# A change to a kernel

A Trainium2 kernel in raw Bass. Each change is traced through the code before it is run; then its result is given, and at the end why.

## The inputs

The reference program's inputs, by name, type and shape:

~~~text
L0_attn_x: float32 [4, 256, 256]
L0_attn_q_kernel: float32 [16, 256, 128]
L0_attn_kv_kernel: float32 [2, 8, 256, 128]
L0_attn_out_kernel: float32 [16, 128, 256]
L0_attn_q_norm_scale: float32 [128]
L0_attn_k_norm_scale: float32 [128]
L0_ffn_w_gate: float32 [256, 1024]
L0_ffn_w_up: float32 [256, 1024]
L0_ffn_w_down: float32 [1024, 256]
L1_attn_W_K: float32 [16, 128, 256]
L1_attn_W_Q: float32 [16, 128, 256]
L1_attn_W_V: float32 [16, 128, 256]
L1_attn_W_O: float32 [256, 2048]
L1_ffn_W1: float32 [1024, 256]
L1_ffn_W2: float32 [256, 1024]
L1_ffn_W3: float32 [1024, 256]
~~~

## The kernel

This version passes the check below. Parts that the changes do not touch are left out, as marked.

~~~python
from contextlib import ExitStack
import concourse.bass as bass
from concourse import mybir
F32 = mybir.dt.float32
F32R = mybir.dt.float32r
BF16 = mybir.dt.bfloat16
ALU = mybir.AluOpType
ACT = mybir.ActivationFunctionType
AX_X = mybir.AxisListType.X
P = 128
D = 256
NC = D // P
TOK = 1024
TILES = TOK // P
DH = 128
PAIRS = 8
UNITS = 8 * PAIRS
HID = 1024
LN_EPS = 1e-5
RMS_EPS = 1e-6
ATTN_SCALE = 0.08838834764831845
ROPE_BASE = 10000.0
LOW = -3.0e38
MASKED = -1.0e30
WA = (1024, 1536)
WA_FFN = 2048
# ... lines 27 to 32 stand in the diff
    return it is not None or 0 <= c < UNITS
def need(eng, sem, it, c, per=1):
    if it is not None:
        eng.wait_ge(sem, it * (LOOP_STEP * per // 1) + c)
    elif c > 0:
        eng.wait_ge(sem, c)
def need_pairs(eng, sem, it, c, per_pair):
    if it is not None:
        eng.wait_ge(sem, it * (2 * per_pair) + c)
    elif c > 0:
        eng.wait_ge(sem, c)
def build(nc, x_in, wa, wax, wb, wdown0, w2t, consts, scales, out):
    with ExitStack() as ctx:
        def sb(name, shape, dt=F32):
            return ctx.enter_context(nc.sbuf_tensor(name, shape, dt))
        def sem(name):
            return ctx.enter_context(nc.semaphore(name))
        bank = [ctx.enter_context(nc.psum_tensor(f"bank{i}", [P, 512], F32)) for i in range(8)]
        S_BANK, PJ_BANK, TQ_BANK, PT_BANK, O_BANK, OP_BANK = 0, 2, 4, 5, 6, 7
# ... lines 52 to 54 left out
        raw_a = sb("raw_a", [P, 2, 1536])
        raw_b = sb("raw_b", [P, 2, WB_FFN])
        a_w = [[sb(f"a_{part}{s}", [P, WA_FFN], F32R) for part in ("hi", "lo")] for s in range(2)]
        b_w = [[sb(f"b_{part}{s}", [P, WB_FFN], F32R) for part in ("hi", "lo")] for s in range(2)]
# ... lines 59 to 64 left out
        rowmax = sb("rowmax", [P, 2, 2])
        negmax = sb("negmax", [P, 2, 2])
        rowsum = sb("rowsum", [P, 4, 2])
        rinv = sb("rinv", [P, 4, 2])
        squares = sb("squares", [P, 384])
        sumsq = sb("sumsq", [P, 2, 3])
        meansq = sb("meansq", [P, 2, 3])
        rms_r = sb("rms_r", [P, TILES, 3])
        rot_a = sb("rot_a", [P, 2, 384])
        rot_b = sb("rot_b", [P, 2, 384])
        cos_t = sb("cos_t", [P, 2, 3, DH])
        sin_t = sb("sin_t", [P, 2, 3, DH])
# ... lines 77 to 85 stand in the diff
        ln_stats = sb("ln_stats", [P, 2, 6])
        ln_mv = sb("ln_mv", [P, TILES, 2])
        ln_ve = sb("ln_ve", [P, TILES])
        ln_r = sb("ln_r", [P, TILES])
        gate = sb("gate", [P, 2, 512])
# ... lines 91 to 103 stand in the diff
                 "proj", "vproj", "qkev", "vev", "sq", "ss", "ms", "rp", "rot", "radd", "roped", "tq", "tqev",
                 "a0hi", "a0", "ahi", "a", "bhi", "b")
        at = [{n: sem(f"L{L}_{n}") for n in names} for L in range(2)]
        raw_as = [[sem(f"L{L}_raw_a{s}") for s in range(2)] for L in range(2)]
        raw_bs = [[sem(f"L{L}_raw_b{s}") for s in range(2)] for L in range(2)]
        fnames = ("whi", "w", "gate", "up", "silu", "h", "abs", "cmp", "hs", "hi", "lo", "down", "xadd")
        ff = [{n: sem(f"F{f}_{n}") for n in fnames} for f in range(2)]
        s_bf, s_w2hi, s_w2lo, s_hadmm, s_hadev = (sem(n) for n in ("butterfly", "w2_hi_made", "w2_lo_made", "had_product", "w2_made"))
        s_out = sem("stored")
        def ffn_pieces(f):
            rest, main = WA_FFN - WA[f], WA[f]
# ... lines 115 to 119 left out
        pieces = [ffn_pieces(f) for f in range(2)]
        def pieces_until(f, last):
            return max(i + 1 for i, p in enumerate(pieces[f]) if p[0] == last)
        def ln_dve_stats(dve, st, t):
            i = 8 * st + t
            nc.vector.bn_stats(ln_stats[:, t % 2, :], x[:, t, :]).then_inc(ln["stats"], 1)
            dve.wait_ge(ln["stats"], i + 1)
            nc.vector.bn_aggr(ln_mv[:, t, :], ln_stats[:, t % 2, :]).then_inc(ln["mv"], 1)
            dve.wait_ge(ln["mv"], i + 1)
            nc.vector.tensor_scalar(ln_ve[:, t:t + 1], ln_mv[:, t, 1:2], LN_EPS, None, ALU.add).then_inc(ln["ve"], 1)
        def ln_pool(pool, st, t):
            i = 8 * st + t
            pool.wait_ge(ln["ve"], i + 1)
            nc.gpsimd.tensor_tensor(ln_r[:, t:t + 1], ln_ve[:, t:t + 1], neg_half[:, 0:1], ALU.pow).then_inc(ln["r"], 1)
        def ln_dve_scale(dve, st, t):
            i = 8 * st + t
            dve.wait_ge(ln["r"], i + 1)
            if i >= 4:
                dve.wait_ge(ln["turned"], i - 3)
            nc.vector.tensor_scalar(xn[:, t % 4, :], x[:, t, :], ln_mv[:, t, 0:1], ln_r[:, t:t + 1],
                                    ALU.subtract, ALU.mult).then_inc(ln["xn"], 1)
        def ln_pe(pe, st, t, bk):
            i = 8 * st + t
            pe.wait_ge(ln["xn"], i + 1)
            for c in range(NC):
                mm = pe.transpose(bank[bk][:, c * P:(c + 1) * P], xn[:, t % 4, c * P:(c + 1) * P], ident)
            mm.then_inc(ln["turned"], 1)
        def ln_act(act, st, t, bk):
            i = 8 * st + t
            act.wait_ge(ln["turned"], i + 1)
            src = bank[bk][:, 0:D].rearrange("p (c t) -> p c t", c=NC)
            nc.scalar.copy(xT[0][:, :, t * P:(t + 1) * P], src).then_inc(ln["hi"], 1)
        def ln_dve_lo(dve, st, t, bk):
            i = 8 * st + t
            dve.wait_ge(ln["hi"], i + 1)
            src = bank[bk][:, 0:D].rearrange("p (c t) -> p c t", c=NC)
            nc.vector.tensor_tensor(xT[1][:, :, t * P:(t + 1) * P], src, xT[0][:, :, t * P:(t + 1) * P].bitcast(F32),
                                    ALU.subtract).then_inc(ln["lo"], 1)
        def pe_slot(pe, L, it, c):
# ... lines 159 to 175 left out
            if live(it, m):
# ... lines 177 to 181 left out
                for i, (h, (l, r)) in enumerate([(h, p) for h in range(2) for p in PASSES]):
                    mm = pe.matmul(bank[OP_BANK][:, 0:D], enc[l][:, h, t * P:(t + 1) * P],
# ... lines 184 to 186 left out
            if live(it, m):
# ... lines 188 to 197 left out
                if L == 0:
                    need(pe, s["rot"], it, m - 1)
                    for i, (g, (l, r)) in enumerate([(g, p) for g in range(NC) for p in PASSES]):
                        mm = pe.matmul(ps[:, :], xT[l][:, g, t * P:(t + 1) * P], a_w[slot][r][:, g * 512:(g + 1) * 512],
                                       start=i == 0, stop=i == 5)
                else:
                    half, w = t // 4, t % 4
                    need(pe, s["qkev"], it, m - 1)
                    for i, (g, (l, r)) in enumerate([(g, p) for g in range(NC) for p in PASSES]):
                        mm = pe.matmul(ps[:, :], a_w[slot][l][:, g * 768 + w * P:g * 768 + (w + 1) * P],
                                       xT[r][:, g, half * 512:(half + 1) * 512], start=i == 0, stop=i == 5)
                mm.then_inc(s["proj"], 1)
            if L == 1:
                m = c + 5
                if live(it, m):
# ... lines 213 to 216 left out
                    for i, (g, (l, r)) in enumerate([(g, p) for g in range(NC) for p in PASSES]):
                        mm = pe.matmul(bank[TQ_BANK][:, 0:D], xT[l][:, g, t * P:(t + 1) * P],
# ... lines 219 to 292 left out
        def dve_slot(dve, L, it, c):
# ... lines 294 to 306 left out
                nc.vector.tensor_tensor(x[:, t, :], bank[OP_BANK][:, 0:D], x[:, t, :], ALU.add).then_inc(s["opadd"], 1)
# ... lines 308 to 313 left out
            if live(it, m):
                w = m % 8
                need(dve, s["ehi"], it, m + 1)
                dst = slice((w // 2) * D, (w // 2 + 1) * D)
# ... lines 318 to 359 left out
        def split(hi, lo, src, eng, s_hi, wait, s_lo):
            nc.gpsimd.tensor_tensor(hi, src, zero[:, 0:1].broadcast_to(list(src.shape)), ALU.add).then_inc(s_hi, 1)
            wait()
            nc.gpsimd.tensor_tensor(lo, src, hi.bitcast(F32), ALU.subtract).then_inc(s_lo, 1)
        def pool_slot(pool, L, it, c):
# ... lines 365 to 380 left out
            if (it is not None or 0 <= m < 64) and m % 2 == 0:
                pair, part = m // 8 + 1, m % 8 // 2
                w, slot = WA[L] // 4, pair % 2
                if part == 0:
# ... lines 385 to 388 left out
                    if L == 1 and it is None and pair == 1:
                        pool.wait_ge(ff[0]["up"], 16)
                cs = slice(part * w, (part + 1) * w)
# ... lines 392 to 395 left out
            if (it is not None or -8 <= m < 56) and m % 2 == 0:
                pair, part = m // 8 + 1, m % 8 // 2
                w, slot = WB // 4, pair % 2
                if part == 0:
                    need_pairs(pool, raw_bs[L][slot], it, 16 * (pair // 2 + 1), 8)
                    need(pool, s["op"], it, 8 * (pair - 1))
                    if L == 1 and it is None and pair == 0:
                        pool.wait_ge(ff[0]["down"], 12)
                    if L == 1 and it is None and pair == 1:
                        pool.wait_ge(ff[0]["down"], 16)
                cs = slice(part * w, (part + 1) * w)
# ... lines 407 to 421 stand in the diff
            base = 16 * f + 8
            for j in range(4):
                i = 4 * k + j
                r = i % 3
                if j == 0:
                    pe.wait_ge(ln["lo"], base + 4 * (th + 1))
                    if k < 2:
                        if k == 0:
                            pe.wait_ge(L["a"], 32)
                        pe.wait_ge(s["w"], pieces_until(f, "x0" if t == 0 else "x1"))
                if i >= 3:
                    pe.wait_ge(s["silu"], i - 2)
                    pe.wait_ge(s["h"], i - 2)
                elif i == 0:
                    pe.wait_ge(L["max"], 2 * UNITS)
                elif i == 1:
# ... lines 438 to 444 stand in the diff
                        c0 = g * HID + up * 512 + j * P
# ... lines 446 to 451 stand in the diff
            for tt in range(4):
                d = 4 * k + tt
                if tt == 0:
                    pe.wait_ge(s["hi"], 4 * k + 4)
# ... lines 456 to 540 stand in the diff
            dve.wait_ge(s["silu"], i + 1)
            dve.wait_ge(s["up"], i + 1)
            if i == 0:
                dve.wait_ge(at[f]["scores"], UNITS)
            if k >= 2:
                dve.wait_ge(s["hi"], 4 * k - 4)
# ... lines 547 to 552 stand in the diff
            dve.wait_ge(s["down"], d + 1)
            nc.vector.tensor_tensor(x[:, t, :], bank[6 + d % 2][:, 0:D], x[:, t, :], ALU.add).then_inc(s["xadd"], 1)
            if f == 0 and k % 2 == 1:
                dve.wait_ge(s["xadd"], d + 1)
# ... lines 557 to 617 stand in the diff
            if ring == "a":
                pool.wait_ge(raw_as[f][slot], 16 * (load // 2 + 1))
                if what == "a9":
                    pool.wait_ge(L["proj"], UNITS)
                    if f == 1:
                        pool.wait_ge(L["vproj"], UNITS)
                source, dst = raw_a[:, slot, src:src + 512], a_w[slot]
            else:
                pool.wait_ge(L["op"], UNITS - 8 * (1 - slot))
                if f == 0:
                    pool.wait_ge(raw_bs[0][slot], 16 * (load // 2 + 1))
                    source = raw_b[:, slot, src:src + 512]
                else:
                    pool.wait_ge(s_hadev, 4)
                    a = 4 * slot + src // D
                    source = w2_a[:, a:a + 2, :].rearrange("p a d -> p (a d)")
                dst = b_w[slot]
# ... lines 635 to 646 stand in the diff
            for j in range(4):
                pool.wait_ge(s["hi"], 4 * k + j + 1)
                pool.wait_ge(s["down"], 4 * k) if k else pool.wait_ge(at[0]["op"], UNITS)
# ... lines 650 to 662 stand in the diff
                    slot = pair % 2
                    if L == 1 and it is None and pair < 2:
                        sp.wait_ge(ff[0]["w"], pieces_until(0, f"x{pair}"))
                        sp.wait_ge(ff[0]["w"], pieces_until(0, f"b{pair}"))
                    if it is None and pair == 2:
                        sp.wait_ge(s["a0"], 1 if L == 0 else 4)
                    else:
                        need_pairs(sp, s["a"], it, 4 * (pair - 2), 4)
                    n = pair if it is None else it * 2 + pair
                    if not (L == 0 and it is None and pair == 0):
                        sp.dma_start(raw_a[:, slot, 0:WA[L]], wa[L][n]).then_inc(raw_as[L][slot], 16)
                    if it is not None or pair < PAIRS:
                        need_pairs(sp, s["b"], it, 4 * (pair - 1), 4)
                        sp.dma_start(raw_b[:, slot, 0:WB], wb[L][n]).then_inc(raw_bs[L][slot], 16)
                for pair in range(4):
                    load(None, pair)
# ... lines 679 to 684 stand in the diff
                sp.wait_ge(s["a"], 32)
                sp.dma_start(raw_a[:, 0, 0:rest], wax[L][0]).then_inc(raw_as[L][0], 16)
                if L == 0:
                    for h in range(2):
                        sp.wait_ge(s["b"], 28 + 4 * h)
                        sp.dma_start(raw_b[:, h, :], wdown0[h]).then_inc(raw_bs[0][h], 16)
                sp.wait_ge(ff[L]["w"], pieces_until(L, "a9"))
                sp.dma_start(raw_a[:, 1, 0:rest], wax[L][1]).then_inc(raw_as[L][1], 16)
            o_v = out.rearrange("(t p) d -> p t d", p=P)
            sp.wait_ge(ff[1]["xadd"], 8)
            sp.dma_start(o_v[:, 0:4, :], x[:, 0:4, :]).then_inc(s_out, 16)
            for t in range(4, 8):
                sp.wait_ge(ff[1]["xadd"], 8 + t + 1)
                sp.dma_start(o_v[:, t, :], x[:, t, :]).then_inc(s_out, 16)
            sp.wait_ge(s_out, 5 * 16)
        @block.gpsimd
        def _(pool):
            nc.gpsimd.memset(zero[:, :], 0.0).then_inc(s_zero, 1)
# ... lines 703 to 831 stand in the diff
    had = np.ones((1, 1), np.float32)
    while had.shape[0] < P:
        had = np.block([[had, had], [had, -had]])
    past, window = i[None, :] <= i[:, None], i[None, :] > i[:, None]
    low = np.float32(MASKED)
    tri = np.where(past, np.float32(0), low)
    win = np.where(window, np.float32(0), low)
    mask0 = np.concatenate([tri, win, tri], 1)
    mask1 = np.concatenate([tri, np.zeros((P, P)), tri], 1)
    frac = np.arange(0, DH, 2, dtype=np.float32) / np.float32(DH)
    timescale = (np.float32(ROPE_BASE) ** frac).astype(np.float32)
    angle = np.arange(2 * P, dtype=np.float32)[:, None] / timescale
# ... lines 844 to 850 stand in the diff
    from concourse.bass_utils import run_bass_kernel_spmd
    a = {n: np.asarray(v) for n, v in inputs.items()}
    def rows(w):
        return w.reshape(NC, P, -1).transpose(1, 0, 2)
    q, kv = a["L0_attn_q_kernel"], a["L0_attn_kv_kernel"]
    pairs0 = [rows(np.concatenate([q[2 * p], q[2 * p + 1], kv[0, p], kv[1, p]], 1)).reshape(P, -1) for p in range(PAIRS)]
    wq, wk, wv = (a[f"L1_attn_W_{n}"].transpose(0, 2, 1) for n in "QKV")
    pairs1 = [rows(np.concatenate([wq[2 * p], wk[2 * p], wq[2 * p + 1], wk[2 * p + 1], wv[2 * p], wv[2 * p + 1]], 1))
# ... lines 859 to 869 left out
    w2t = a["L1_ffn_W2"].T.reshape(8, P, D).transpose(1, 0, 2).reshape(P, -1)
# ... lines 871 to 885 left out
~~~

## The check

Each version is built for the chip and then run in the instruction-level simulator with its race detector on. The run must end, and the outputs must be finite and agree with the reference within bounds. A version can fail by a data race, a semaphore race, a deadlock, NaN or inf, wrong values, a read of memory that it has not written, or a refusal by the build. The simulator fills memory that was never written with NaN and refuses most reads of bytes that still belong to an earlier tile.

## Change 1, to the kernel above

~~~diff
--- before.py
+++ after.py
@@ -27,6 +27,7 @@
 WB = 512
 WB_FFN = 1024
 FIRST_SLOT, LOOP_FROM, LOOP_STEP, LOOPS, LAST_SLOT = -5, 11, 16, 3, 70
+FIRST_TAIL = UNITS - 8 + 7
 HI_HI, HI_LO, LO_HI = (0, 0), (0, 1), (1, 0)
 PASSES = (HI_HI, HI_LO, LO_HI)
 def live(it, c):
@@ -77,9 +78,9 @@
         cst = sb("cst", [P, 1536])
         scl = sb("scl", [P, 4, DH])
         ident = cst[:, 0:128]
-        mask = [cst[:, 256:640], cst[:, 640:1024]]
-        cos_c = cst[:, 1024:1280].rearrange("p (i d) -> p i d", i=2)
-        sin_c = cst[:, 1280:1536].rearrange("p (i d) -> p i d", i=2)
+        mask = [cst[:, 768:1152], cst[:, 1152:1536]]
+        cos_c = cst[:, 256:512].rearrange("p (i d) -> p i d", i=2)
+        sin_c = cst[:, 512:768].rearrange("p (i d) -> p i d", i=2)
         had_r = sb("had_r", [P, P], F32R)
         zero = sb("zero", [P, 1])
         neg_half = sb("neg_half", [P, TILES])
@@ -91,13 +92,14 @@
         hid = qk[:, :, :].rearrange("p (b h) t -> p b (h t)", b=2).rearrange("p b (j t) -> p b j t", j=4)
         mag = v[:, 0, :, :].rearrange("p t d -> p (t d)").rearrange("p (j t) -> p j t", j=4)
         cmp = sb("cmp", [P, 6, 512], BF16)
-        cnt = sb("cnt", [P, 2, 512], BF16)
+        cnt = sb("cnt", [P, 4, 512], BF16)
         encf = [e[:, :, :].rearrange("p h t -> p (h t)").rearrange("p (j t) -> p j t", j=4) for e in enc]
         w2_a = sb("w2_a", [P, 8, D])
         w2_b = v[:, 1, :, :]
         w2_s = [sb("w2_hi", [P, 512], F32R), sb("w2_lo", [P, 512], F32R)]
         s_x = [sem(f"x_loaded{i}") for i in range(4)]
-        s_cst, s_scl, s_w2 = sem("consts_loaded"), sem("scales_loaded"), sem("w2_loaded")
+        s_ident, s_rope, s_mask = sem("identity_loaded"), sem("rotation_loaded"), sem("masks_loaded")
+        s_scl, s_w2 = sem("scales_loaded"), sem("w2_loaded")
         s_zero, s_half, s_tab, s_scq, s_hadr = (sem(n) for n in ("zero_set", "half_set", "tables_made", "qscale_made", "had_copied"))
         ln = {n: sem("ln_" + n) for n in ("stats", "mv", "ve", "r", "xn", "turned", "hi", "lo")}
         names = ("scores", "max", "nb", "exp", "rinv", "pnorm", "pt", "ptev", "pv", "ehi", "elo", "op", "opadd",
@@ -407,15 +409,17 @@
                 done = 4 * pair + part + 1
                 split(b_w[slot][0][:, cs], b_w[slot][1][:, cs], raw_b[:, slot, cs], pool, s["bhi"],
                       lambda: need_pairs(pool, s["bhi"], it, done, 4), s["b"])
-        def slots(eng, L, body, tail):
+        def slots(eng, L, body, head, tail):
             for c in range(FIRST_SLOT, LOOP_FROM):
                 body(eng, L, None, c)
+                if c < FIRST_SLOT + 4:
+                    head(c - FIRST_SLOT + 4)
             with eng.Fori(0, LOOPS) as it:
                 for j in range(LOOP_STEP):
                     body(eng, L, it, LOOP_FROM + j)
             for c in range(LOOP_FROM + LOOP_STEP * LOOPS, LAST_SLOT + 1):
                 body(eng, L, None, c)
-                tail(c)
+                tail(c - FIRST_TAIL)
         def pe_gate_up(pe, f, k):
             s, L = ff[f], at[f]
             th, t = k // 2, k % 2
@@ -438,7 +442,7 @@
                     pe.wait_ge(L["rot" if f == 0 else "qkev"], UNITS)
                 else:
                     pe.wait_ge(L["ptev"], UNITS)
-                    pe.wait_ge(ln["lo"], base + 8)
+                    pe.wait_ge(ln["lo"], base + 4)
                 for up in range(2):
                     ps = bank[2 * r + up]
                     for q, (g, (l, rr)) in enumerate([(g, p) for g in range(NC) for p in PASSES]):
@@ -446,6 +450,15 @@
                         mm = pe.matmul(ps[:, :], a_w[t][l][:, c0:c0 + P], xT[rr][:, g, th * 512:(th + 1) * 512],
                                        start=q == 0, stop=q == 5)
                     mm.then_inc(s["up" if up else "gate"], 1)
+                if k == 0:
+                    for tile in ((4,), (5, 6), (7,), ())[j]:
+                        if tile == 4:
+                            pe.wait_ge(L["elo"], UNITS)
+                        elif tile == 5:
+                            pe.wait_ge(L["opadd"], UNITS)
+                        else:
+                            pe.wait_ge(ln["lo"], base + tile - 1)
+                        ln_pe(pe, 2 * f + 1, tile, 6 + tile % 2)
         def pe_down(pe, f, k):
             s, L = ff[f], at[f]
             t = k % 2
@@ -456,85 +469,118 @@
                     pe.wait_ge(s["lo"], 4 * k + 4)
                     if k < 2:
                         pe.wait_ge(s["w"], pieces_until(f, f"b{t}"))
-                if d == 0:
-                    pe.wait_ge(L["elo"], UNITS)
-                    pe.wait_ge(L["opadd"], UNITS)
+                if d < 2:
+                    pe.wait_ge(ln["lo"], 16 * f + 16)
+                if f == 0 and tt == 0 and k == 2:
+                    pe.wait_ge(s_hadev, 2)
                 if d >= 2:
                     pe.wait_ge(s["xadd"], d - 1)
                 for q, (j, (l, r)) in enumerate([(j, p) for j in range(4) for p in PASSES]):
                     mm = pe.matmul(bank[6 + d % 2][:, 0:D], encf[l][:, j, tt * P:(tt + 1) * P],
                                    b_w[t][r][:, j * D:(j + 1) * D], start=q == 0, stop=q == 11)
                 mm.then_inc(s["down"], 1)
-        def pe_ln(pe, f, th):
-            for t in range(4 * th, 4 * th + 4):
-                pe.wait_ge(ff[f]["xadd"], 8 * (th + 1))
-                pe.wait_ge(ln["lo"], 8 * (2 * f + 2) + t - 1)
-                ln_pe(pe, 2 * f + 2, t, 6 + t % 2)
-        def pe_ffn(pe, f):
-            pe_gate_up(pe, f, 0)
-            pe_gate_up(pe, f, 1)
-            pe_down(pe, f, 0)
-            pe_gate_up(pe, f, 2)
-            pe_down(pe, f, 1)
-            pe_gate_up(pe, f, 3)
-            if f == 0:
-                pe_ln(pe, f, 0)
-                pe.wait_ge(s_hadr, 1)
-                pe.wait_ge(ln["lo"], 16 + 4)
-                for q in range(4):
-                    pe.wait_ge(s_w2lo, q + 1)
-                    if q >= 2:
-                        pe.wait_ge(s_hadev, q - 1)
-                    for r in range(2):
-                        mm = pe.matmul(bank[6 + q % 2][:, :], had_r[:, :], w2_s[r][:, :], start=r == 0, stop=r == 1)
-                    mm.then_inc(s_hadmm, 1)
-                pe.wait_ge(s_hadev, 4)
-            pe_down(pe, f, 2)
-            pe_down(pe, f, 3)
-            if f == 0:
-                pe_ln(pe, f, 1)
+        def pe_hadamard(pe, q):
+            pe.wait_ge(s_w2lo, q + 1)
+            pe.wait_ge(ff[0]["xadd"], (4, 8, 12, 12)[q])
+            if q:
+                pe.wait_ge(s_hadev, q)
+            for r in range(2):
+                mm = pe.matmul(bank[6][:, :], had_r[:, :], w2_s[r][:, :], start=r == 0, stop=r == 1)
+            mm.then_inc(s_hadmm, 1)
+        def pe_ffn0(pe):
+            pe_gate_up(pe, 0, 0)
+            pe_gate_up(pe, 0, 1)
+            pe_gate_up(pe, 0, 2)
+            pe_down(pe, 0, 0)
+            pe_gate_up(pe, 0, 3)
+            pe.wait_ge(s_hadr, 1)
+            pe_hadamard(pe, 0)
+            pe.wait_ge(s_hadev, 1)
+            pe_down(pe, 0, 1)
+            pe_hadamard(pe, 1)
+            pe_down(pe, 0, 2)
+            for t in range(4):
+                pe.wait_ge(ff[0]["xadd"], 12)
+                pe.wait_ge(s_hadev, 2)
+                pe.wait_ge(ln["lo"], 16 + max(t - 1, 0))
+                ln_pe(pe, 2, t, 6 + t % 2)
+            pe.wait_ge(ln["lo"], 20)
+            pe_hadamard(pe, 2)
+            pe_hadamard(pe, 3)
+            pe.wait_ge(s_hadev, 4)
+            pe_down(pe, 0, 3)
+        def pe_ffn1(pe):
+            pe_gate_up(pe, 1, 0)
+            pe_gate_up(pe, 1, 1)
+            pe_down(pe, 1, 0)
+            pe_gate_up(pe, 1, 2)
+            pe_down(pe, 1, 1)
+            pe_gate_up(pe, 1, 3)
+            pe_down(pe, 1, 2)
+            pe_down(pe, 1, 3)
         def act_silu(act, f, i):
             s = ff[f]
             act.wait_ge(s["gate"], i + 1)
             if i >= 2:
                 act.wait_ge(s["h"], i - 1)
             nc.scalar.activation(gate[:, i % 2, :], bank[2 * (i % 3)][:, :], ACT.Silu).then_inc(s["silu"], 1)
-        def act_ffn(act, f):
+        def act_ln_gate(act, f):
+            st = 2 * f + 1
+            ln_act(act, st, 4, 6)
+            act_silu(act, f, 0)
+            ln_act(act, st, 5, 7)
+            ln_act(act, st, 6, 6)
+            act_silu(act, f, 1)
+            ln_act(act, st, 7, 7)
+            act_silu(act, f, 2)
+            act_silu(act, f, 3)
+        def act_hi(act, f, k):
             s = ff[f]
-            act_silu(act, f, 0)
-            act_silu(act, f, 1)
+            if k == 0:
+                act.wait_ge(at[f]["op"], UNITS)
+            else:
+                act.wait_ge(s["down"], 4 * k)
+            for j in range(4):
+                act.wait_ge(s["hs" if f == 0 else "h"], 4 * k + j + 1)
+                nc.scalar.copy(encf[0][:, j, :], hid[:, k % 2, j, :]).then_inc(s["hi"], 1)
+        def act_hadamard(act, q):
+            act.wait_ge(s_hadmm, q + 1)
+            nc.scalar.mul(w2_a[:, 2 * q:2 * q + 2, :].rearrange("p a d -> p (a d)"), bank[6][:, :],
+                          float(HID) ** -0.5).then_inc(s_hadev, 1)
+        def act_ffn0(act):
+            s = ff[0]
+            act_ln_gate(act, 0)
             for k in range(4):
-                act_silu(act, f, 4 * k + 2)
-                act_silu(act, f, 4 * k + 3)
-                if f == 0 and k == 3:
-                    for t in range(4):
-                        ln_act(act, 2, t, 6 + t % 2)
-                    for q in range(4):
-                        act.wait_ge(s_hadmm, q + 1)
-                        nc.scalar.mul(w2_a[:, 2 * q:2 * q + 2, :].rearrange("p a d -> p (a d)"), bank[6 + q % 2][:, :],
-                                      float(HID) ** -0.5).then_inc(s_hadev, 1)
-                if f == 0:
+                if k:
                     for j in range(4):
-                        act.wait_ge(s["h"], 4 * k + j + 1)
-                        if k >= 1:
-                            act.wait_ge(s["cmp"], 6 * k)
-                        elif j == 0:
-                            act.wait_ge(at[0]["pv"], UNITS)
-                        nc.scalar.activation(mag[:, j, :], hid[:, k % 2, j, :], ACT.Abs).then_inc(s["abs"], 1)
+                        act_silu(act, 0, 4 * k + j)
+                if k == 0:
+                    act.wait_ge(at[0]["pv"], UNITS)
+                for j in range(4):
+                    act.wait_ge(s["h"], 4 * k + j + 1)
+                    if k:
+                        act.wait_ge(s["cmp"], 6 * k)
+                    nc.scalar.activation(mag[:, j, :], hid[:, k % 2, j, :], ACT.Abs).then_inc(s["abs"], 1)
+                if k == 3:
+                    act_hadamard(act, 0)
+                if k:
+                    act_hi(act, 0, k - 1)
+            act_hadamard(act, 1)
+            for t in range(4):
+                ln_act(act, 2, t, 6 + t % 2)
+            act_hadamard(act, 2)
+            act_hadamard(act, 3)
+            act_hi(act, 0, 3)
+        def act_ffn1(act):
+            act_ln_gate(act, 1)
+            for k in range(4):
+                if k:
+                    act_silu(act, 1, 4 * k + 2)
+                    act_silu(act, 1, 4 * k + 3)
                 if k < 3:
-                    act_silu(act, f, 4 * k + 4)
-                    act_silu(act, f, 4 * k + 5)
-                for j in range(4):
-                    act.wait_ge(s["hs" if f == 0 else "h"], 4 * k + j + 1)
-                    if j == 0:
-                        if k == 0:
-                            act.wait_ge(at[f]["op"], UNITS)
-                        else:
-                            act.wait_ge(s["down"], 4 * k)
-                    nc.scalar.copy(encf[0][:, j, :], hid[:, k % 2, j, :]).then_inc(s["hi"], 1)
-            if f == 0:
-                for t in range(4, 8):
-                    ln_act(act, 2, t, 6 + t % 2)
+                    act_silu(act, 1, 4 * k + 4)
+                    act_silu(act, 1, 4 * k + 5)
+                act_hi(act, 1, k)
         def dve_hidden(dve, f, i):
             s = ff[f]
             k, j = i // 4, i % 4
@@ -547,6 +593,17 @@
                 dve.wait_ge(s["lo"], 4 * k - 4)
             nc.vector.tensor_tensor(hid[:, k % 2, j, :], bank[2 * (i % 3) + 1][:, :], gate[:, i % 2, :],
                                     ALU.mult).then_inc(s["h"], 1)
+        def dve_ln_hidden(dve, f):
+            st = 2 * f + 1
+            ln_dve_scale(dve, st, 7)
+            ln_dve_lo(dve, st, 4, 6)
+            dve_hidden(dve, f, 0)
+            ln_dve_lo(dve, st, 5, 7)
+            ln_dve_lo(dve, st, 6, 6)
+            dve_hidden(dve, f, 1)
+            ln_dve_lo(dve, st, 7, 7)
+            dve_hidden(dve, f, 2)
+            dve_hidden(dve, f, 3)
         def dve_xadd(dve, f, k, tt):
             s = ff[f]
             d, t = 4 * k + tt, 4 * (k // 2) + tt
@@ -557,61 +614,72 @@
                 ln_dve_stats(dve, 2, t)
         def dve_compare(dve, k, n):
             s = ff[0]
-            a, b = ((0, 1), (0, 2), (0, 3), (1, 2), (1, 3), (2, 3))[n]
+            a, b = ((0, 1), (0, 2), (1, 2), (0, 3), (1, 3), (2, 3))[n]
             dve.wait_ge(s["abs"], 4 * k + b + 1)
             nc.vector.tensor_tensor(cmp[:, n, :], mag[:, a, :], mag[:, b, :], ALU.is_ge).then_inc(s["cmp"], 1)
-        def dve_keep(dve, k, chain):
+        s_cnt = sem("kept_counts")
+        def dve_keep(dve, k, between=()):
             s = ff[0]
-            C01, C02, C03, C12, C13, C23 = range(6)
+            C01, C02, C12, C03, C13, C23 = range(6)
             rules = ((C01, C02, C03, ALU.add, ALU.is_ge, 1.5), (C12, C13, C01, ALU.subtract, ALU.is_ge, 0.5),
                      (C02, C12, C23, ALU.subtract, ALU.is_lt, 0.5), (C03, C13, C23, ALU.add, ALU.is_lt, 1.5))
             dve.wait_ge(s["cmp"], 6 * k + 6)
-            for j, (a, b, c, op, keep, than) in enumerate(rules):
-                nc.vector.tensor_tensor(cnt[:, j % 2, :], cmp[:, a, :], cmp[:, b, :], ALU.add).then_inc(chain, 1)
-                dve.wait_ge(chain, 8 * k + 2 * j + 1)
-                nc.vector.tensor_tensor(cnt[:, j % 2, :], cnt[:, j % 2, :], cmp[:, c, :], op).then_inc(chain, 1)
-                dve.wait_ge(chain, 8 * k + 2 * j + 2)
+            for j, (a, b, _, _, _, _) in enumerate(rules):
+                nc.vector.tensor_tensor(cnt[:, j, :], cmp[:, a, :], cmp[:, b, :], ALU.add).then_inc(s_cnt, 1)
+            for j, (_, _, c, op, _, _) in enumerate(rules):
+                dve.wait_ge(s_cnt, 8 * k + j + 1)
+                nc.vector.tensor_tensor(cnt[:, j, :], cnt[:, j, :], cmp[:, c, :], op).then_inc(s_cnt, 1)
+            for j, (_, _, _, _, keep, than) in enumerate(rules):
+                dve.wait_ge(s_cnt, 8 * k + 4 + j + 1)
                 h = hid[:, k % 2, j, :]
-                nc.vector.scalar_tensor_tensor(out=h, in0=cnt[:, j % 2, :], scalar=than, in1=h, op0=keep,
+                nc.vector.scalar_tensor_tensor(out=h, in0=cnt[:, j, :], scalar=than, in1=h, op0=keep,
                                                op1=ALU.mult).then_inc(s["hs"], 1)
-        s_cnt = sem("kept_counts")
-        def dve_ln_rest(dve, th):
-            for t in range(4 * th, 4 * th + 4):
+                if between and j % 2 == 1:
+                    between[j // 2]()
+        def dve_ffn0(dve):
+            dve_ln_hidden(dve, 0)
+            for k in range(4):
+                if k:
+                    for j in range(4):
+                        dve_hidden(dve, 0, 4 * k + j)
+                for n in range(6):
+                    if k >= 2 and n in (0, 2, 3, 5):
+                        dve_xadd(dve, 0, k - 2, (0, 2, 3, 5).index(n))
+                    dve_compare(dve, k, n)
+                if k < 3:
+                    dve_keep(dve, k)
+            for t in range(4):
                 ln_dve_scale(dve, 2, t)
-            for t in range(4 * th, 4 * th + 4):
+            def two(tt):
+                dve_xadd(dve, 0, 2, tt)
+                dve_xadd(dve, 0, 2, tt + 1)
+            two(0)
+            dve_keep(dve, 3, (lambda: two(2), lambda: None))
+            for t in range(4):
                 ln_dve_lo(dve, 2, t, 6 + t % 2)
-        def dve_ffn(dve, f):
-            s = ff[f]
-            dve_hidden(dve, f, 0)
-            dve_hidden(dve, f, 1)
+            for tt in range(4):
+                dve_xadd(dve, 0, 3, tt)
+                if tt:
+                    ln_dve_scale(dve, 2, 3 + tt)
+            ln_dve_scale(dve, 2, 7)
+        def dve_ffn1(dve):
+            s = ff[1]
+            dve_ln_hidden(dve, 1)
             for k in range(4):
-                dve_hidden(dve, f, 4 * k + 2)
-                dve_hidden(dve, f, 4 * k + 3)
-                if f == 0 and k == 3:
-                    for t in range(4):
-                        ln_dve_lo(dve, 2, t, 6 + t % 2)
-                for n in range(6):
-                    if f == 0:
-                        dve_compare(dve, k, n)
-                    if n >= 2 and k >= 1:
-                        dve_xadd(dve, f, k - 1, n - 2)
-                if f == 0 and k == 2:
-                    for t in range(4):
-                        ln_dve_scale(dve, 2, t)
+                if k:
+                    dve_hidden(dve, 1, 4 * k + 2)
+                    dve_hidden(dve, 1, 4 * k + 3)
+                    for tt in range(4):
+                        dve_xadd(dve, 1, k - 1, tt)
                 if k < 3:
-                    dve_hidden(dve, f, 4 * k + 4)
-                    dve_hidden(dve, f, 4 * k + 5)
-                if f == 0:
-                    dve_keep(dve, k, s_cnt)
-                else:
-                    for j in range(4):
-                        dve.wait_ge(s["hi"], 4 * k + j + 1)
-                        nc.vector.tensor_tensor(encf[1][:, j, :], hid[:, k % 2, j, :], encf[0][:, j, :].bitcast(F32),
-                                                ALU.subtract).then_inc(s["lo"], 1)
+                    dve_hidden(dve, 1, 4 * k + 4)
+                    dve_hidden(dve, 1, 4 * k + 5)
+                for j in range(4):
+                    dve.wait_ge(s["hi"], 4 * k + j + 1)
+                    nc.vector.tensor_tensor(encf[1][:, j, :], hid[:, k % 2, j, :], encf[0][:, j, :].bitcast(F32),
+                                            ALU.subtract).then_inc(s["lo"], 1)
             for tt in range(4):
-                dve_xadd(dve, f, 3, tt)
-            if f == 0:
-                dve_ln_rest(dve, 1)
+                dve_xadd(dve, 1, 3, tt)
         def pool_piece(pool, f, n):
             what, ring, slot, col, src, load = pieces[f][n]
             s, L = ff[f], at[f]
@@ -635,12 +703,12 @@
             split(dst[0][:, col:col + 512], dst[1][:, col:col + 512], source, pool, s["whi"],
                   lambda: pool.wait_ge(s["whi"], n + 1), s["w"])
         def pool_tail(pool, f):
-            def tail(c):
-                n = c - (LOOP_FROM + LOOP_STEP * LOOPS)
+            def tail(t):
+                n = t + FIRST_TAIL - (LOOP_FROM + LOOP_STEP * LOOPS)
                 if n < 5:
                     pool_piece(pool, f, n)
-                if 7 <= c - (UNITS - 8) <= 14:
-                    ln_pool(pool, 2 * f + 1, c - (UNITS - 8) - 7)
+                if t >= 0:
+                    ln_pool(pool, 2 * f + 1, t)
             return tail
         def pool_lo(pool, k):
             s = ff[0]
@@ -650,13 +718,11 @@
                 nc.gpsimd.tensor_tensor(encf[1][:, j, :], hid[:, k % 2, j, :], encf[0][:, j, :].bitcast(F32),
                                         ALU.subtract).then_inc(s["lo"], 1)
         block = ctx.enter_context(nc.Block())
-        last_op = UNITS - 8
         @block.sync
         def _(sp):
             x_v = x_in.rearrange("(t p) d -> p t d", p=P)
             for i in range(4):
                 sp.dma_start(x[:, 2 * i:2 * i + 2, :], x_v[:, 2 * i:2 * i + 2, :]).then_inc(s_x[i], 16)
-            sp.dma_start(w2_a[:, :, :].rearrange("p a d -> p (a d)"), w2t).then_inc(s_w2, 16)
             for L in range(2):
                 s = at[L]
                 def load(it, pair):
@@ -679,6 +745,8 @@
                 with sp.Fori(0, 2) as it:
                     load(it, 4)
                     load(it, 5)
+                if L == 0:
+                    sp.dma_start(w2_a[:, :, :].rearrange("p a d -> p (a d)"), w2t).then_inc(s_w2, 16)
                 load(None, 8)
                 load(None, 9)
                 rest = WA_FFN - WA[L]
@@ -703,129 +771,133 @@
             nc.gpsimd.memset(neg_half[:, :], -0.5).then_inc(s_half, 1)
             pool.wait_ge(s_zero, 1)
             pool.wait_ge(s_half, 1)
-            pool.wait_ge(s_cst, 16)
-            for t in range(TILES):
+            for t in range(4):
                 ln_pool(pool, 0, t)
-                if t == 1:
-                    pool.wait_ge(s_scq, 1)
-                    for tab, c, sc in ((cos_t, cos_c, 0), (sin_t, sin_c, 2)):
-                        for a in range(3):
-                            nc.gpsimd.tensor_tensor(tab[:, :, a, :], c, scl[:, sc + a // 2, :].unsqueeze(1).broadcast_to([P, 2, DH]),
-                                                    ALU.mult).then_inc(s_tab, 1)
+            pool.wait_ge(s_rope, 16)
+            pool.wait_ge(s_scq, 1)
+            for tab, c, sc in ((cos_t, cos_c, 0), (sin_t, sin_c, 2)):
+                for a in range(3):
+                    nc.gpsimd.tensor_tensor(tab[:, :, a, :], c, scl[:, sc + a // 2, :].unsqueeze(1).broadcast_to([P, 2, DH]),
+                                            ALU.mult).then_inc(s_tab, 1)
+            for t in range(4, TILES):
+                ln_pool(pool, 0, t)
+            slots(pool, 0, pool_slot, lambda t: None, pool_tail(pool, 0))
+            for n in range(5, len(pieces[0])):
+                pool_piece(pool, 0, n)
+            pool.wait_ge(s_ident, 16)
             nc.gpsimd.tensor_tensor(had_r[:, :], cst[:, 128:256], zero[:, 0:1].broadcast_to([P, P]), ALU.add).then_inc(s_hadr, 1)
-            for L in range(2):
-                slots(pool, L, pool_slot, pool_tail(pool, L))
-                for n in range(5, len(pieces[L])):
-                    pool_piece(pool, L, n)
-                if L == 1:
-                    break
-                pool_lo(pool, 0)
-                pool.wait_ge(s_w2, 16)
-                src, dst, n = w2_a[:, :, :], w2_b, 0
-                for h in (4, 2, 1):
-                    a = src.rearrange("p (g s h) d -> p g s (h d)", s=2, h=h)
-                    b = dst.rearrange("p (g s h) d -> p g s (h d)", s=2, h=h)
-                    nc.gpsimd.tensor_tensor(b[:, :, 0, :], a[:, :, 0, :], a[:, :, 1, :], ALU.add).then_inc(s_bf, 1)
-                    nc.gpsimd.tensor_tensor(b[:, :, 1, :], a[:, :, 0, :], a[:, :, 1, :], ALU.subtract).then_inc(s_bf, 1)
-                    n += 2
-                    pool.wait_ge(s_bf, n)
-                    src, dst = dst, src
-                pool_lo(pool, 1)
-                for q in range(4):
-                    if q == 0:
-                        for t in range(4):
-                            ln_pool(pool, 2, t)
-                    if q == 1:
-                        pool_lo(pool, 2)
-                    if q:
-                        pool.wait_ge(s_hadmm, q)
-                    split(w2_s[0][:, :], w2_s[1][:, :], src[:, 2 * q:2 * q + 2, :].rearrange("p a d -> p (a d)"), pool, s_w2hi,
-                          lambda: pool.wait_ge(s_w2hi, q + 1), s_w2lo)
-                pool.wait_ge(raw_as[1][0], 16)
-                pool.wait_ge(ff[0]["up"], 12)
-                w = WA[1] // 4
-                for part in range(4):
-                    cs = slice(part * w, (part + 1) * w)
-                    if part == 3:
-                        pool_lo(pool, 3)
-                    split(a_w[0][0][:, cs], a_w[0][1][:, cs], raw_a[:, 0, cs], pool, at[1]["a0hi"],
-                          lambda: pool.wait_ge(at[1]["a0hi"], part + 1), at[1]["a0"])
-                for t in range(4, 8):
-                    ln_pool(pool, 2, t)
+            pool_lo(pool, 0)
+            pool.wait_ge(s_w2, 16)
+            src, dst, n = w2_a[:, :, :], w2_b, 0
+            for h in (4, 2, 1):
+                a = src.rearrange("p (g s h) d -> p g s (h d)", s=2, h=h)
+                b = dst.rearrange("p (g s h) d -> p g s (h d)", s=2, h=h)
+                nc.gpsimd.tensor_tensor(b[:, :, 0, :], a[:, :, 0, :], a[:, :, 1, :], ALU.add).then_inc(s_bf, 1)
+                nc.gpsimd.tensor_tensor(b[:, :, 1, :], a[:, :, 0, :], a[:, :, 1, :], ALU.subtract).then_inc(s_bf, 1)
+                n += 2
+                pool.wait_ge(s_bf, n)
+                src, dst = dst, src
+            def w2_part(q):
+                if q:
+                    pool.wait_ge(s_hadmm, q)
+                split(w2_s[0][:, :], w2_s[1][:, :], src[:, 2 * q:2 * q + 2, :].rearrange("p a d -> p (a d)"), pool, s_w2hi,
+                      lambda: pool.wait_ge(s_w2hi, q + 1), s_w2lo)
+            w2_part(0)
+            pool_lo(pool, 1)
+            pool.wait_ge(raw_as[1][0], 16)
+            pool.wait_ge(ff[0]["up"], 12)
+            w = WA[1] // 4
+            for part in range(4):
+                cs = slice(part * w, (part + 1) * w)
+                split(a_w[0][0][:, cs], a_w[0][1][:, cs], raw_a[:, 0, cs], pool, at[1]["a0hi"],
+                      lambda: pool.wait_ge(at[1]["a0hi"], part + 1), at[1]["a0"])
+            pool_lo(pool, 2)
+            for t in range(4):
+                ln_pool(pool, 2, t)
+            w2_part(1)
+            w2_part(2)
+            w2_part(3)
+            pool_lo(pool, 3)
+            for t in range(4, 8):
+                ln_pool(pool, 2, t)
+            slots(pool, 1, pool_slot, lambda t: None, pool_tail(pool, 1))
+            for n in range(5, len(pieces[1])):
+                pool_piece(pool, 1, n)
         @block.scalar
         def _(act):
+            act.dma_start(cst[:, 0:256], consts[:, 0:256]).then_inc(s_ident, 16)
             act.dma_start(raw_a[:, 0, 0:WA[0]], wa[0][0]).then_inc(raw_as[0][0], 16)
-            act.dma_start(cst[:, :], consts).then_inc(s_cst, 16)
             act.dma_start(scl[:, :, :], scales).then_inc(s_scl, 16)
+            act.dma_start(cst[:, 256:768], consts[:, 256:768]).then_inc(s_rope, 16)
+            act.dma_start(cst[:, 768:1536], consts[:, 768:1536]).then_inc(s_mask, 16)
             act.wait_ge(raw_as[0][0], 16)
             nc.scalar.copy(a_w[0][0][:, 0:WA[0]], raw_a[:, 0, 0:WA[0]]).then_inc(at[0]["a0hi"], 1)
-            for t in range(TILES):
-                ln_act(act, 0, t, 4 + t % 2)
+            for t in range(4):
+                ln_act(act, 0, t, 4 + t)
             for L in range(2):
-                def tail(c):
-                    t = c - last_op - 9
-                    if 0 <= t < 8:
-                        if t == 0:
+                def tail(t):
+                    if 2 <= t < 6:
+                        if t == 2:
                             act.wait_ge(at[L]["proj"], UNITS)
                             if L == 1:
                                 act.wait_ge(at[L]["vproj"], UNITS)
-                        ln_act(act, 2 * L + 1, t, 4)
-                slots(act, L, act_slot, tail)
-                tail(LAST_SLOT + 1)
-                tail(LAST_SLOT + 2)
-                act_ffn(act, L)
+                        ln_act(act, 2 * L + 1, t - 2, TQ_BANK)
+                slots(act, L, act_slot, lambda t: ln_act(act, 2 * L, t, 6 + t % 2), tail)
+                (act_ffn0, act_ffn1)[L](act)
         @block.vector
         def _(dve):
-            dve.wait_ge(s_scl, 16)
-            for n, i in enumerate((0, 2)):
-                ins = nc.vector.tensor_scalar(scl[:, i, :], scl[:, i, :], ATTN_SCALE, None, ALU.mult)
-            ins.then_inc(s_scq, 1)
+            for t in range(4):
+                dve.wait_ge(s_x[t // 2], 16)
+                ln_dve_stats(dve, 0, t)
+            for t in range(4):
+                ln_dve_scale(dve, 0, t)
             dve.wait_ge(at[0]["a0hi"], 1)
             nc.vector.tensor_tensor(a_w[0][1][:, 0:WA[0]], raw_a[:, 0, 0:WA[0]], a_w[0][0][:, 0:WA[0]].bitcast(F32),
                                     ALU.subtract).then_inc(at[0]["a0"], 1)
-            for t in range(TILES + 2):
-                if t < TILES:
-                    dve.wait_ge(s_x[t // 2], 16)
-                    ln_dve_stats(dve, 0, t)
-                if 1 <= t <= TILES:
-                    ln_dve_scale(dve, 0, t - 1)
-                if 2 <= t:
-                    ln_dve_lo(dve, 0, t - 2, 4 + t % 2)
+            dve.wait_ge(s_scl, 16)
+            nc.vector.tensor_scalar(scl[:, 0::2, :], scl[:, 0::2, :], ATTN_SCALE, None, ALU.mult).then_inc(s_scq, 1)
+            for t in range(4):
+                ln_dve_lo(dve, 0, t, 4 + t)
+            for t in range(4, TILES):
+                dve.wait_ge(s_x[t // 2], 16)
+                ln_dve_stats(dve, 0, t)
+            for t in range(4, TILES):
+                ln_dve_scale(dve, 0, t)
             dve.wait_ge(s_tab, 6)
+            dve.wait_ge(s_mask, 16)
             for L in range(2):
-                def tail(c):
-                    t = c - last_op - 7
-                    if 0 <= t < 8:
-                        dve.wait_ge(at[L]["opadd"], last_op + t + 1)
+                def tail(t):
+                    if 0 <= t:
+                        dve.wait_ge(at[L]["opadd"], UNITS - 8 + t + 1)
                         ln_dve_stats(dve, 2 * L + 1, t)
-                    if 0 <= t - 1 < 8:
+                    if 1 <= t:
                         ln_dve_scale(dve, 2 * L + 1, t - 1)
-                    if 0 <= t - 2 < 8:
-                        ln_dve_lo(dve, 2 * L + 1, t - 2, 4)
-                slots(dve, L, dve_slot, tail)
-                tail(LAST_SLOT + 1)
-                tail(LAST_SLOT + 2)
-                dve_ffn(dve, L)
+                    if 2 <= t < 6:
+                        ln_dve_lo(dve, 2 * L + 1, t - 2, TQ_BANK)
+                slots(dve, L, dve_slot, lambda t: ln_dve_lo(dve, 2 * L, t, 6 + t % 2), tail)
+                (dve_ffn0, dve_ffn1)[L](dve)
         @block.tensor
         def _(pe):
-            pe.wait_ge(s_cst, 16)
-            for t in range(TILES):
-                if t >= 2:
-                    pe.wait_ge(ln["lo"], t - 1)
-                ln_pe(pe, 0, t, 4 + t % 2)
-            pe.wait_ge(ln["lo"], TILES)
+            pe.wait_ge(s_ident, 16)
+            for t in range(4):
+                ln_pe(pe, 0, t, 4 + t)
             for L in range(2):
-                def tail(c):
-                    t = c - last_op - 8
-                    if 0 <= t < 8:
-                        if t == 0:
+                def head(t):
+                    if L == 0:
+                        pe.wait_ge(ln["lo"], t - 1)
+                    else:
+                        pe.wait_ge(ff[0]["xadd"], 16)
+                        pe.wait_ge(ln["lo"], 16 + t - 1)
+                    ln_pe(pe, 2 * L, t, 6 + t % 2)
+                def tail(t):
+                    if 1 <= t < 5:
+                        if t == 1:
                             pe.wait_ge(at[L]["tqev" if L == 0 else "vev"], UNITS)
                         else:
-                            pe.wait_ge(ln["lo"], 8 * (2 * L + 1) + t)
-                        ln_pe(pe, 2 * L + 1, t, 4)
-                slots(pe, L, pe_slot, tail)
-                tail(LAST_SLOT + 1)
-                pe_ffn(pe, L)
+                            pe.wait_ge(ln["lo"], 8 * (2 * L + 1) + t - 1)
+                        ln_pe(pe, 2 * L + 1, t - 1, TQ_BANK)
+                slots(pe, L, pe_slot, head, tail)
+                (pe_ffn0, pe_ffn1)[L](pe)
 def shape_constants(np):
     i = np.arange(P)
     ident = np.eye(P, dtype=np.float32)
@@ -844,7 +916,7 @@
     cos, sin = np.cos(angle.astype(np.float64)), np.sin(angle.astype(np.float64))
     cos = np.concatenate([cos, cos], 1).reshape(2, P, DH).transpose(1, 0, 2).reshape(P, 2 * DH)
     sin = np.concatenate([-sin, sin], 1).reshape(2, P, DH).transpose(1, 0, 2).reshape(P, 2 * DH)
-    return np.concatenate([ident, had, mask0, mask1, cos, sin], 1).astype(np.float32)
+    return np.concatenate([ident, had, cos, sin, mask0, mask1], 1).astype(np.float32)
 def kernel(**inputs):
     import numpy as np
     import concourse.bacc as bacc
~~~

### Trace

1. Hunks in order.
- `FIRST_TAIL = 64-8+7 = 63`.
- `cst` is relaid as cos, sin, mask0, mask1.
- `cnt` grows to four slices.
- `s_cst` becomes `s_ident`, `s_rope`, `s_mask`.
- `slots` gains `head`.
- Layernorm tiles 4..7 of stages 1 and 3 move into gate/up k=0 on banks 6 and 7.
- The Hadamard products use bank 6 only.
- PE, ACT and DVE FFN code is split per layer.
- The compare order and the `dve_keep` chain change.
- The Pool order changes, and the `w2_a` load moves.
- Stage 0 uses banks 4..7. Tiles 4..7 of stages 0 and 2 go into heads.
- `shape_constants` is reordered.

2. Constants. The host gives ident 0:128, had 128:256, cos 256:512, sin 512:768, mask0 768:1152, mask1 1152:1536. The slices match. Three ACT DMAs carry separate semaphores. PE waits `s_ident` before the first transpose, Pool waits it before `had_r` and waits `s_rope` before the tables, and DVE waits `s_mask` before its slots. `cnt` adds 2 KiB per partition, a small growth.

3. Start-up order. DVE does stats and scale 0..3, then waits `a0hi`, then writes `scl[:, 0::2, :]` and increments `s_scq`. Pool does r 0..3, the tables, then r 4..7. Is there a cycle? Apart from loads, DVE reaches `s_scq` needing only r 1..4 and ACT's copy. Scale 4 then needs r 5, which follows the tables, which need only `s_rope` and `s_scq`. There is no cycle.

4. Heads, L=0. c=-5..-2 gives t=4..7. Tile 4 on bank 6 waits `ln["lo"]` 3, so tile 2 has left bank 6. Tile 5 on bank 7 waits 4, tile 6 waits 5, tile 7 waits 6. ACT and DVE name the same bank, `6 + t % 2`. DVE's scale 7 waits `turned` 4, met by the prologue.

5. The removed `pe.wait_ge(ln["lo"], TILES)`: what orders the projection of unit 0 after xT tile 0? The old L=1 path had no printed wait past 16+6=22 before its slots, yet its projections need 24. So some `ln["lo"]` wait must sit in the left-out slot lines. Whether it covers L=0, and whether it counts per tile or asks for 8 at once, is not printed. The printed placement fits a per-tile or per-half form: `vproj` uses m=c+5, tile 4 falls at c=-1, and heads finish at c=-2. This stays the main uncertainty.

6. Tail, L=0. c=64..67 gives PE tiles 0..3 on bank 4. The first waits `tqev` 64, then tile 1 waits lo 9, tile 2 waits 10, tile 3 waits 11. ACT and DVE take tile 0 at t=2 and tile 3 at t=5. DVE scales tiles 0..6, with tile 6 (i=14) waiting `turned` 11. Pool supplies r for t=0..7. xT overwrites follow ACT's `proj` 64 wait, plus `vproj` for L=1.

7. Gate/up k=0, base=8. j=0 waits lo 12. Tile 4 on bank 6 waits `elo` 64. After j=1, tile 5 on bank 7 waits `opadd` 64 and tile 6 on bank 6 waits lo 13, which is tile 4's. After j=2, tile 7 waits lo 14, which is tile 5's. DVE runs scale 7, lo 4, hidden 0, lo 5, lo 6, hidden 1, lo 7. ACT runs tile 4, silu 0, tiles 5 and 6, silu 1, tile 7. Each need precedes its waiter on PE: tile 7's lo 14 needs hidden 0, which needs `silu` 1 and `up` 1. At i=2, banks 4 and 5 need lo 12, and bank 4's last user was tile 3. k=2 reads th=1 and waits lo 16. `pe_down` d<2 waits 16, or 32 for f=1.

8. FFN 0, the first trips on PE: GU0, GU1, GU2, down0. GU2's i=11 waits `h` 9, hidden 8, which needs `hi` 4 and `lo` 4. ACT makes hi 0 in its k=1 trip after `hs` from keep 0, and Pool's `pool_lo(0)` needs `op` 64. Neither needs down0. DVE's xadd 0..3 come in k=2 after hidden 8..11, whose products precede down0 on PE. That closes without a cycle.

9. Middle. GU3 precedes had0. Hidden 12 needs lo 8, from `pool_lo(1)`, which needs down 4 and hi 8. had0 waits w2lo 1 and xadd 4, freeing bank 6. ACT scales it after abs k=3, and PE waits `s_hadev` 1 before down1. xadd 4..7 run during compare 3, which gives stats for stage 2 tiles 0..3. Pool then does a0 (needing `up` 12, so GU2 has finished with a_w[0]), lo 2 (down 8, hi 12), ln 0..3, w2_part(1). had1 wants w2lo 2, xadd 8, hadev 1: all available.

10. End. down2 waits hadev 2. d=10 waits xadd 9 and d=11 waits xadd 10; `two(0)` gives 9 and 10, and `two(2)` inside keep 3 gives 12. The stage 2 transposes wait xadd 12 and hadev 2; tile 2 waits lo 17, tile 3 waits 18. had2 follows lo 20, and had3 waits hadev 3. `w2_part(3)` waits hadmm 3. ACT's order is had1, tiles 0..3, had2, had3, hi 3, matching PE. Then hadev 4, down3 with lo 16. DVE's scale 4 after xadd 13 needs r 21, from Pool after lo 3, which down3 already required.

11. `dve_keep`: with k=3, first adds reach 25..28, second adds 29..32. The second waits 24+j+1 and the select waits 28+j+1. Every same-engine read after write has a wait, one of the cures that the Trainium skill's VectorE page names. For k+1, the write of `cnt` follows the wait on `cmp`, whose compares DVE issues after the read. The C names follow the new pair order: C12 is index 2, C03 index 3. `cmp` is read only after 6k+6.

12. Is the Hadamard source safe? The butterfly goes w2_a to w2_b, back to w2_a, then to w2_b, so `src` is `w2_b`. ACT's writes into `w2_a` follow `s_bf` 6. `w2_b` is `v[:, 1]`, free since `pool_lo(0)` waited `op` 64. The moved load still has `s_w2` 16 in front of its first reader.

13. L=1 heads. PE waits xadd 16 and lo 19..22; tile 4 on bank 6 follows xadd 15 and lo 19. xn tiles 4..7 are scaled at the end of `dve_ffn0`. xT tiles 4..7 are overwritten after GU3 in PE order.

14. FFN 1. DVE k=1 does hidden 6 and 7, then xadd 0..3; down0 follows GU1 and needs hi and lo 4 from k=0. Later trips repeat this, and GU3 after down1 needs hi and lo 8 from trip k=1. It completes.

15. Weighing: no printed fault was found. The riskiest new access is the bank 6/7 transposes inside gate/up k=0, closed by the `elo`, `opadd` and `base + tile - 1` waits. The remaining risk is step 5's unseen projection wait, which could give a race on L=0 or a deadlock. The forecast is a pass.

Verdict before the run: it passes the check (chance of passing: 73 in 100).

### Result

The version passed the check.

## Why change 1 passed

A near version deadlocked:

~~~text
DeadlockException: Deadlock detected!
simulate(): machine quiescent with 14 timeline(s) still parked — deadlock:
  Core 0: PL waits for ACT, ACT waits for PE, PE waits for PL.
  The program has branches, so an instruction said to be still to come may never run.
  Core 0: PL is stuck at I-821 (EventSemaphore, just before kernel.py:718): F0_hi (Sem203) is 12 and must be >= 13. ACT I-1842 (TensorCopy, kernel.py:545) would add 1, but comes 2 instructions after I-1839, where ACT is stuck; 3 more instructions would add to it.
  Core 0: ACT is stuck at I-1839 (Activation, kernel.py:
~~~

From that version to this one:

~~~diff
--- before.py
+++ after.py
@@ -817,6 +817,6 @@
             w2_part(1)
             w2_part(2)
+            w2_part(3)
             pool_lo(pool, 3)
-            w2_part(3)
             for t in range(4, 8):
                 ln_pool(pool, 2, t)
~~~

The easiest place to break is the end of layer 0's FFN, where Pool, ACT and PE form a chain.

- Pool's `pool_lo(pool, 3)` waits for `s["hi"]` 13 and upward. ACT produces those counts in `act_hi(act, 0, 3)`, placed after `act_hadamard(act, 3)`.
- `act_hadamard(act, 3)` waits for `s_hadmm` 4.
- PE gives that count in `pe_hadamard(pe, 3)`, after `pe.wait_ge(s_w2lo, q + 1)`, which is 4.
- Only Pool's `w2_part(3)` makes `s_w2lo` 4.

Here `w2_part(3)` stands before `pool_lo(pool, 3)`. It needs only `s_hadmm` 3, from the product before it, so the chain opens.

The near version swaps those two calls. Its message has Pool stuck with `F0_hi` at 12, needing 13. The missing increment is an ACT copy issued after the Activation where ACT is parked. ACT waits for PE and PE waits for Pool. The Activation is likely the `nc.scalar.mul` of `act_hadamard(act, 3)`, and PE's wait likely `s_w2lo` 4; the printed message breaks off before naming either. The rule comes from the code: each engine's stream takes these waits in program order, so an increment placed behind a wait that depends on it never comes.

On a chip. No chip run of this version is shown, and a pass in the simulator leaves that open.

The trace in hindsight. The forecast was right. Step 10 decided it: it set PE's and ACT's order side by side and gave `w2_part(3)` its wait on `s_hadmm` 3. It never said that `w2_part(3)` must precede `pool_lo(pool, 3)`, the one order the near version breaks, so the real risk is only partly closed.

Step 10 is false in "scale 4 after xadd 13": the loop does `dve_xadd` for tt=1 first, so scale 4 follows xadd 14. The conclusion is unchanged.

Step 5 rests on left-out lines and a guess about the projection's `ln["lo"]` wait. The pass shows that no race or deadlock arose there in the simulator. The form of that wait stays unseen.

To carry over. When work on several engines is reordered around a shared semaphore chain, write each engine's order side by side and check that the call producing a count stands before any wait on the same engine that depends on that count through the others.
